# A change to a kernel

A Trainium2 kernel in raw Bass. Each change is traced through the code before it is run; then its result is given, and at the end why.

## The inputs

From the reference program:

~~~python
kernel_name = 'mk_flamingo_gated_d1_seqx_r8_c08eb0'
~~~

The reference program's inputs, by name, type and shape:

~~~text
x: float32 [64, 64, 128]
ctx_512: float32 [64, 64, 64]
g_xattn: float32 [1]
g_ffn: float32 [1]
L0_xattn_Wq: float32 [128, 128]
L0_xattn_bq: float32 [128]
L0_xattn_Wk: float32 [64, 128]
L0_xattn_bk: float32 [128]
L0_xattn_Wv: float32 [64, 128]
L0_xattn_bv: float32 [128]
L0_ffn_Wr: float32 [128, 8]
L0_ffn_br: float32 [8]
L0_ffn_W1: float32 [8, 128, 512]
L0_ffn_W2: float32 [8, 512, 128]
~~~

## The kernel

This version passes the check below. Parts that the changes do not touch are left out, as marked.

~~~python
from contextlib import ExitStack
import concourse.bass as bass
from concourse import mybir
P = 128
F32 = mybir.dt.float32
BF16 = mybir.dt.bfloat16
I32 = mybir.dt.int32
ALU = mybir.AluOpType
ACT = mybir.ActivationFunctionType
AX = mybir.AxisListType
LN_EPS = 1e-5
GT = 4
# ... lines 13 to 18 left out
SHIFT, RSTD, SCALE, TOKEN, ROW = 128, 129, 130, 131, 132
def after(eng, s, g, each=1):
    if g >= 0:
        eng.wait_ge(s, (g + 1) * each)
def attention_moe(nc, x, ctx_in, g_xattn, g_ffn, Wq, bq, Wk, bk, Wv, bv, Wr, br, W1, W2, out):
    B, S, D = x.shape
    KD = ctx_in.shape[2]
    KA = KD + 1
    E, _, F = W1.shape
# ... lines 28 to 30 left out
    XW = E + D
    VW = XW + 1
    N = B * S
    TILES = N // P
    NG = TILES // GT
    FC = F // P
    H = P // 2
    FULL = (N - E * (P - 1)) // P + 1
    HALVES = (N - FULL * P + E * (H - 1)) // H
    PAIRS = HALVES - HALVES // 2
# ... lines 41 to 51 stand in the diff
    BATCH_AT = {first: i for i, (_, first, _) in enumerate(BATCHES)}
# ... lines 53 to 61 stand in the diff
    assert (FULL, HALVES) == (25, 21) and PAIRS == PAIRED + 1
    assert D == P and S == 64 and KD == 64 and GT * P == 512 and NG == 8 and F == 512
    assert (E - 1) * REGION // P + 1 < 256
# ... lines 65 to 69 left out
    with ExitStack() as stack:
# ... lines 71 to 74 left out
        def bank(name, n=1):
            return stack.enter_context(nc.psum_tensor(name, [P, n, 512], F32))
        x_all = sb("x_all", [P, TILES, XW])
# ... lines 78 to 82 left out
        wvg_sb = sb("wvg_sb", [KA, VW])
# ... lines 84 to 90 left out
        before = sb("before", [P, P], BF16)
# ... lines 92 to 103 left out
        rows = sb("rows", [P, TILES, E + ROW])
# ... lines 105 to 110 left out
        ctxT = [sb(f"ctxT_{i}", [KA, GT // 2, 2, 2, S]) for i in range(3)]
# ... lines 112 to 114 left out
        probsT = [sb(f"probsT_{i}", [P, GT // 2, P]) for i in range(2)]
        values = [sb(f"values_{i}", [P, GT, VW]) for i in range(2)]
        inv_sum = sb("inv_sum", [P, 2, GT // 2, 1])
# ... lines 118 to 135 left out
        weights_at = sb("weights_at", [1, FULL + HALVES], I32)
        tile_at = sb("tile_at", [1, FULL + HALVES], I32)
        counts = sb("counts", [1, E])
        count_up = [sb(f"count_up_{s}", [1, E], I32) for s in range(len(STAGES))]
# ... lines 140 to 143 left out
        taken = [sb(f"taken_{s}", [1, E + 1]) for s in range(len(STAGES))]
# ... lines 145 to 165 left out
        tok = [sb(f"tok_{j}", [P, ROW]) for j in range(FFN_TILES)]
        tokn = [sb(f"tokn_{i}", [P, D]) for i in range(2)]
        toknT = [sb(f"toknT_{i}", [P, P]) for i in range(DEEP)]
        w1_now = [sb(f"w1_now_{i}", [P, F]) for i in range(DEEP)]
# ... lines 170 to 187 stand in the diff
        wvgT_ps, wvgr_ps = banks_o[:, 1, 0:KA], banks_o[0:KA, 1, P:P + E]
        repeats_ps = bank_s[:, 0:STAGE_TILES[LAST_STAGE][1] - STAGE_TILES[LAST_STAGE][0]]
        tT_ps = bank_x[:, 0:P]
        h_ps = [bank_q, banks_v[:, 0, :], banks_v[:, 1, :], bank_p]
        y_ps = [banks_o[:, 0, 0:D], banks_o[:, 1, 0:D]]
# ... lines 193 to 214 left out
        xnT_done, ctxT_done, qT_done, scores_done, probsT_done, v_done, attn_done, routeT_done, prefix_done = (
            sem("xnT_done"), sem("ctxT_done"), sem("qT_done"), sem("scores_done"), sem("probsT_done"),
            sem("v_done"), sem("attn_done"), sem("routeT_done"), sem("prefix_done"))
        max_done, x_routed, sums_done, x2_ready, bn2, aggregated2, ln2_stats = (
            sem("max_done"), sem("x_routed"), sem("sums_done"), sem("x2_ready"),
            sem("bn2"), sem("aggregated2"), sem("ln2_stats"))
        rstd2_ready = sem("rstd2_ready")
        scaled_done, logits_ready, routing, onehot_ready, summed, place_done, placed = (
            sem("scaled_done"), sem("logits_ready"), sem("routing"), sem("onehot_ready"), sem("summed"),
            sem("place_done"), sem("placed"))
        ROUTING = 5
        scattered = [sem(f"scattered{s}") for s in range(len(STAGES))]
        pads_ready, guards_written = sem("pads_ready"), sem("guards_written")
        counts_done, counts_copied, table_step, table_ready = (
            sem("counts_done"), sem("counts_copied"), sem("table_step"), sem("table_ready"))
        starts_ready, repeats_ready, repeats_done, skip_ready = (
            sem("starts_ready"), sem("repeats_ready"), sem("repeats_done"), sem("skip_ready"))
        tok_in = [sem(f"tok_in{j}") for j in range(FFN_TILES)]
# ... lines 233 to 238 left out
        def live(g):
            return 0 <= g < NG
        def parts(j):
            return P if j < FULL + PAIRED else H
        def loads(j):
            return 32 if FULL <= j < FULL + PAIRED else 16
        def x_of(g, t):
            return x_all[:, g * GT + t, E:XW]
        def group(g):
            return slice(g * GT, (g + 1) * GT)
# ... lines 249 to 255 stand in the diff
            return (3, 3) if g == 0 else (2, 2) if g < 2 else (0, GT) if g < 4 else (0, 2) if g < NG - 1 else (0, 0)
        def normed(g, engine):
# ... lines 258 to 260 left out
        def _(sp):
            def load_x(g):
                sp.dma_start(x_all[:, group(g), E:XW], x_tok[:, group(g), :]).then_inc(x_in[g], 16)
# ... lines 264 to 266 left out
            sp.dma_start(x_all[:, 0:half, E:XW], x_tok[:, 0:half, :]).then_inc(x_in[0], 16)
            sp.dma_start(x_all[:, half:GT, E:XW], x_tok[:, half:GT, :]).then_inc(x_in0_rest, 16)
# ... lines 269 to 288 left out
            def load_tiles(first, n):
                for u, r in enumerate(at_regs[0:n]):
                    at = sp.snap(r, min_val=0, max_val=E * REGION - P)
                    sp.dma_start(tok[first + u][:], scratch[bass.ds(at, P), :]).then_inc(tok_in[first + u], 16)
            for s in range(LAST_STAGE):
                sp.wait_ge(table_ready, s + 1)
                for stage, first, n in BATCHES:
# ... lines 296 to 302 left out
            def load_half(p, h, r):
                at = sp.snap(r, min_val=0, max_val=E * REGION - H)
                sp.dma_start(tok[FULL + p][h * H:h * H + H, :], scratch[bass.ds(at, H), :]).then_inc(tok_in[FULL + p], 16)
            def load_w2_second(p, r):
                at = sp.snap(r, min_val=0, max_val=(E - 1) * F)
# ... lines 308 to 312 left out
            for first, n in PAIR_BATCHES:
                seconds = min(n, PAIRED - first)
                at = FULL + PAIRS + first
# ... lines 316 to 323 left out
            sp.wait_ge(tok_out, 16 * FFN_TILES)
        @block.gpsimd
        def _(pool):
# ... lines 327 to 359 left out
            def normalise_one(g, t):
                pool.wait_ge(rstd1_ready, g + 1)
                after(pool, xnT_done, g - NORMED)
                at = g * GT + t
# ... lines 364 to 369 left out
            nc.gpsimd.iota(rows[:, :, E + TOKEN:E + ROW].bitcast(I32), [[P, TILES]], base=0, channel_multiplier=1
# ... lines 371 to 386 left out
            for s in range(1, len(STAGES)):
# ... lines 388 to 400 left out
            def scatter_rows(g, t):
                nc.gpsimd.indirect_dma_start(
                    out=scratch, out_offset=bass.IndirectOffsetOnAxis(ap=row_at[:, g * GT + t:g * GT + t + 1], axis=0),
                    in_=rows[:, g * GT + t, E:E + ROW], in_offset=None
# ... lines 405 to 410 left out
            def scatter_tile(j):
                pool.wait_ge(y_added, j + 1)
                n = parts(j)
                at = tok[j][:, TOKEN:ROW].bitcast(I32) if j < FULL else token_at[0:n, j - FULL:j - FULL + 1]
                nc.gpsimd.indirect_dma_start(
                    out=out_tok, out_offset=bass.IndirectOffsetOnAxis(ap=at, axis=0),
                    in_=tok[j][0:n, 0:D], in_offset=None, bounds_check=N - 1, oob_is_err=False).then_inc(tok_out, 16)
# ... lines 418 to 426 stand in the diff
                scatter_rows(g, t)
                if at in RSTD2_AT:
# ... lines 429 to 435 stand in the diff
            act.dma_start(wk_sb[0:KD, :], Wk).then_inc(fold_w_in, 16)
            act.dma_start(wk_sb[KD:KA, :], bk.rearrange("(a d) -> a d", a=1)).then_inc(fold_w_in, 16)
# ... lines 438 to 443 left out
            def experts_of(i):
                stage, first, n = BATCHES[i]
# ... lines 446 to 449 left out
            def copy_w1(j):
                after(act, h_done, j - DEEP)
                nc.scalar.copy(w1_now[j % DEEP][:], w1_sb[:, bass.ds(w_at[j], F)]).then_inc(w1_copied, 1)
            def normalise(g):
                act.wait_ge(rstd1_ready, g + 1)
                after(act, xnT_done, g - NORMED)
                for t in range(norm_split(g)[1], GT):
                    at = g * GT + t
                    nc.scalar.activation(xn[g % NORMED][:, t, :], x_of(g, t), ACT.Identity, scale=mv1[:, at, 2:3]
                                         ).then_inc(xn_ready_act, 1)
            def copy_xnT(g):
                act.wait_ge(xnT_done, g + 1)
                after(act, qT_done, g - 2)
                nc.scalar.copy(xnT[g % 2][:], bank_x).then_inc(xnT_copied, 1)
            def copy_ctxT(g):
                act.wait_ge(ctxT_done, g + 1)
                after(act, scores_done, g - 3)
                after(act, v_done, g - 3)
# ... lines 468 to 470 left out
            def copy_qT(g):
                act.wait_ge(qT_done, g + 1)
                after(act, scores_done, g - 2)
                after(act, routeT_done, g - 2)
                nc.scalar.activation(qT[g % 2][:], bank_q[0:QR, :], ACT.Identity, bias=bqk_sb[:, 0:1]
                                     ).then_inc(qT_copied, 1)
            def copy_v(g):
                act.wait_ge(v_done, g + 1)
                after(act, attn_done, g - 2)
                nc.scalar.copy(values[g % 2][:].rearrange("p (b t) c -> p b t c", b=2), v_ps).then_inc(v_copied, 1)
            def copy_probsT(g):
                act.wait_ge(probsT_done, g + 1)
                after(act, attn_done, g - 2)
                nc.scalar.copy(probsT[g % 2][:], pT_ps).then_inc(probsT_copied, 1)
            def exp_scores(g):
                after(act, probsT_done, g - 2)
# ... lines 487 to 491 left out
            def tanh_logits(g):
                act.wait_ge(logits_ready, g + 1)
                after(act, onehot_ready, g - 2)
                nc.scalar.activation(tanh_half[g % 2][:], logits[g % 2][:], ACT.Tanh, scale=0.5).then_inc(tanh_ready, 1)
            def normalise_tile(j):
                if j > 0 and j in BATCH_AT:
                    experts_of(BATCH_AT[j])
                if j < FFN_TILES:
                    n = parts(j)
                    act.wait_ge(tok_in[j], loads(j))
                    after(act, toknT_done, j - 2)
                    nc.scalar.activation(tokn[j % 2][0:n, :], tok[j][0:n, 0:D], ACT.Identity, bias=tok[j][0:n, SHIFT:RSTD],
                                         scale=tok[j][0:n, RSTD:SCALE]).then_inc(tokn_ready, 1)
            def gelu(j):
                act.wait_ge(h_done, j + 1)
                after(act, y_done, j - DEEP)
# ... lines 508 to 522 left out
            copy_qT(0)
            copy_ctxT(1)
            normalise(1)
            for k in range(NG):
# ... lines 527 to 532 left out
                else:
                    if live(k + 2):
# ... lines 535 to 546 stand in the diff
                if k == 1:
                    tanh_logits(0)
                if live(k + 3):
# ... lines 550 to 553 left out
            copy_w1(0)
            normalise_tile(0)
# ... lines 556 to 561 stand in the diff
                    copy_w1(2)
# ... lines 563 to 571 stand in the diff
            def stats1_of(g, first=0, end=GT):
                dve.wait_ge(x_in[g], 16)
                for t in range(g * GT + first, g * GT + end):
                    last = nc.vector.bn_stats(stats1[:, t, :], x_all[:, t, E:XW])
# ... lines 576 to 590 left out
            def normalise(g):
                dve.wait_ge(rstd1_ready, g + 1)
                for t in range(0, norm_split(g)[0]):
                    at = g * GT + t
                    nc.vector.tensor_scalar(xn[g % NORMED][:, t, :], x_of(g, t), mv1[:, at, 2:3], None, ALU.mult
                                            ).then_inc(xn_ready_dve, 1)
            def std1(g):
                var, rstd, std = (mv1[:, group(g), c:c + 1] for c in (1, 2, 3))
                dve.wait_ge(rstd1_ready, g + 1)
                nc.vector.tensor_tensor(std, var, rstd, ALU.mult).then_inc(std1_ready, 1)
# ... lines 601 to 612 left out
            def scale_weights():
                dve.wait_ge(value_w_in, 32)
                dve.wait_ge(gates_ready, 1)
                nc.vector.tensor_scalar(wvg_sb[:, E:XW], wv_sb[:], tanh_gates[0:KA, 0:1], None, ALU.mult
                                        ).then_inc(wvg_scaled, 1)
                nc.vector.tensor_scalar(half_gate[:], tanh_gates[:, 1:2], 0.5, None, ALU.mult)
                nc.vector.memset(wvg_sb[0:KD, XW:VW], 0.0)
                nc.vector.memset(wvg_sb[KD:KA, XW:VW], 1.0).then_inc(wvg_ones, 1)
# ... lines 621 to 626 left out
            def row_maxima(g):
                dve.wait_ge(scores_done, g + 1)
                after(dve, probs_ready, g - 2)
                nc.vector.tensor_reduce(minus_max[g % 2][:], s_ps, AX.X, ALU.max, negate=True).then_inc(max_done, 1)
            wide = [P, GT, E]
            def route_x(g):
                dve.wait_ge(routeT_done, g + 1)
                dve.wait_ge(std1_ready, g + 1)
                nc.vector.tensor_tensor(x_all[:, group(g), 0:E], l1_ps[:, :, 0:E], mv1[:, group(g), 3:4].broadcast_to(wide),
                                        ALU.mult).then_inc(x_routed, 1)
            def place_of_group(g):
                dve.wait_ge(prefix_done, g + 1)
                nc.vector.tensor_tensor(place_of[:], prefix_ps(g), onehot[g % 2][:], ALU.mult).then_inc(place_done, 1)
            def place_rows(g):
                dve.wait_ge(place_done, g + 1)
                with nc.allow_low_precision(reason="whole numbers below 2**24 are exact"):
                    nc.vector.tensor_reduce(row_at[:, group(g)], place_of[:], AX.X, ALU.add).then_inc(placed, 1)
            def scale_logits(g):
                dve.wait_ge(rstd2_ready, g + 1)
                nc.vector.tensor_tensor(scaled[:], rows[:, group(g), 0:E], column(g, RSTD).broadcast_to(wide), ALU.mult
                                        ).then_inc(scaled_done, 1)
                nc.vector.scalar_tensor_tensor(out=column(g, SHIFT), in0=column(g, SHIFT), scalar=-1.0,
                                               in1=column(g, RSTD), op0=ALU.mult, op1=ALU.mult)
            def bias_logits(g):
                dve.wait_ge(scaled_done, g + 1)
                after(dve, tanh_ready, g - 2)
                nc.vector.tensor_tensor(logits[g % 2][:], scaled[:], br_sb[:].unsqueeze(1).broadcast_to(wide), ALU.add
# ... lines 654 to 664 stand in the diff
                dve.wait_ge(sums_done, g + 1)
            def residual_last(g):
                residual(g, GT - 1).then_inc(x2_ready, 1)
                dve.wait_ge(x2_ready, g + 1)
            def bn_stats2(g, t):
                return nc.vector.bn_stats(stats2[:, t, :], rows[:, g * GT + t, E:XW])
            def bn_aggr2(g, t):
                return nc.vector.bn_aggr(rows[:, g * GT + t, E + SHIFT:E + SCALE], stats2[:, t, :])
            def choose(c, step):
                if not live(c):
# ... lines 675 to 691 left out
                if step == 4:
                    after(dve, prefix_done, c - 2)
# ... lines 694 to 698 left out
                if step == 6:
                    after(dve, prefix_done, c - 1)
                    nc.vector.tensor_tensor(so_far[(c + 1) % 2][:], so_far[c % 2][:], group_sum[:], ALU.add
                                            ).then_inc(summed, 1)
            def stats2_of(s, t):
                if live(s):
                    last = bn_stats2(s, t)
                    if t == GT - 1:
                        last.then_inc(bn2, 1)
            def aggregate2(s, t):
                if live(s):
                    dve.wait_ge(bn2, s + 1)
                    last = bn_aggr2(s, t)
                    if t == GT - 1:
                        last.then_inc(aggregated2, 1)
            def variance2(s):
                if live(s):
                    dve.wait_ge(aggregated2, s + 1)
                    nc.vector.tensor_scalar(column(s, RSTD), column(s, RSTD), LN_EPS, None, ALU.add
                                            ).then_inc(ln2_stats, 1)
# ... lines 719 to 745 left out
            def copy_counts(s):
                dve.wait_ge(counts_done, s + 1)
                dve.wait_ge(prefix_done, STAGES[s][0])
                if s == COUNT_STAGE:
                    nc.vector.tensor_copy(counts[:], cnt_ps[s][0:1, :])
                    nc.vector.tensor_scalar(count_up[LAST_STAGE][:], cnt_ps[s][0:1, :], float(H - 1), None, ALU.add)
                nc.vector.tensor_copy(count_up[s][:], cnt_ps[s][0:1, :]).then_inc(counts_copied, 1)
            def count_tiles(s):
                dve.wait_ge(table_consts, 1)
                dve.wait_ge(counts_copied, min(s, COUNT_STAGE) + 1)
                link(nc.vector.tensor_scalar(n_tiles[:], count_up[s][:], 6 if s == LAST_STAGE else 7, None,
                                             ALU.logical_shift_right))
            def count_left(s):
                linked()
                nc.vector.tensor_tensor(taken_step[:], taken[s][:, 1:E + 1], taken[s][:, 0:E], ALU.subtract)
                link(nc.vector.scalar_tensor_tensor(out=left[:], in0=taken[s][:, 0:E],
                                                    scalar=-2.0 if s == LAST_STAGE else -1.0, in1=n_tiles[:],
                                                    op0=ALU.mult, op1=ALU.add))
            def sum_tiles(s):
                linked()
                nc.vector.tensor_scalar(region_step[:], taken_step[:], float(P), float(REGION), ALU.mult, ALU.add)
                link(nc.vector.tensor_tensor_scan(end_tile[:, 1:E + 1], ones_e[:], left[:], 0.0, ALU.mult, ALU.add))
            def pass_experts(s):
# ... lines 769 to 779 left out
            def move_rows(s):
                tiles = STAGE_TILES[s][1] - STAGE_TILES[s][0]
                deep = [1, tiles, E]
                linked()
                nc.vector.tensor_reduce(expert[:, 0:tiles], passed[:, 0:tiles, :], AX.X, ALU.add)
                link(nc.vector.tensor_tensor(moved[:, 0:tiles, :], passed[:, 0:tiles, :],
                                             row_step[:].unsqueeze(1).broadcast_to(deep), ALU.mult))
            def place_tiles(s):
# ... lines 788 to 799 left out
            def cap_ends(s):
                linked()
                link(nc.vector.tensor_scalar(end_capped[:], end_tile[:], float(STAGE_TILES[s][1] - STAGE_TILES[s][0]),
                                             None, ALU.min))
            def take_now(s):
                linked()
                link(nc.vector.tensor_tensor(taken_now[:], end_capped[:, 1:E + 1], end_capped[:, 0:E], ALU.subtract))
            def take_tiles(s):
                linked()
                link(nc.vector.tensor_tensor(taken[s + 1][:, 0:E], taken[s][:, 0:E], taken_now[:], ALU.add))
# ... lines 810 to 854 left out
            def experts_of_seconds(first):
                n, at = SECOND_AT[first], FULL + PAIRS + first
# ... lines 857 to 865 left out
            def copy_transposed(j):
                if j < FFN_TILES:
                    n = parts(j)
                    dve.wait_ge(toknT_done, j + 1)
                    after(dve, h_done, j - DEEP)
                    nc.vector.tensor_copy(toknT[j % DEEP][:, 0:n], tT_ps[:, 0:n]).then_inc(toknT_copied, 1)
# ... lines 872 to 895 left out
            for k in range(NG):
                if k < 4:
                    std1(k)
                if k == 1:
                    sums(0)
                    sums_ready(0)
                    residual(0, 0)
                    residual(0, 1)
                    route_x(1)
                    row_maxima(1)
                    residual(0, 2)
                    residual_last(0)
# ... lines 908 to 910 left out
                    scale_logits(0)
                    variance1(6)
                    bias_logits(0)
                    continue
                if k == 2:
                    sums(1)
                    choose(0, 0)
                    row_maxima(2)
                    choose(0, 1)
                    route_x(2)
                    choose(0, 2)
                    sums_ready(1)
                    residual(1, 0)
                    choose(0, 3)
                    residual(1, 1)
                    choose(0, 4)
                    residual(1, 2)
                    choose(0, 5)
                    place_of_group(0)
                    residual_last(1)
                    place_rows(0)
                    choose(0, 6)
                    for t in range(GT):
                        stats2_of(1, t)
                    for t in range(GT):
                        aggregate2(1, t)
                    variance2(1)
                    stats1_of(7, 0, 2)
                    continue
                if k == 0:
                    row_maxima(0)
                    fold_value_weights()
                    route_x(0)
# ... lines 944 to 948 left out
                    aggregate1(4)
                    variance1(4)
# ... lines 951 to 1135 stand in the diff
                if j == 14:
                    place_tiles(5)
                    shift_last_tiles()
                    halve_row_numbers()
                copy_w1_second(j + 3 - FULL)
                mask_repeats(j + 1)
                if j + 4 - FULL in SECOND_AT:
                    experts_of_seconds(j + 4 - FULL)
        @block.tensor
        def _(pe):
            def keep_busy(n, at):
                for _ in range(n):
                    nc.tensor.matmul(at, filler[:, 0:P], filler[:], start=True, stop=True)
# ... lines 1149 to 1156 left out
            def transpose_xn(g):
                if g > 0:
                    after(pe, ctxT_copied, min(g, NG - 1))
                for t in range(GT):
                    xn_of(g, t)
                    last = nc.tensor.transpose(bank_x[:, t * P:(t + 1) * P], xn[g % NORMED][:, t, :], ident[:])
                last.then_inc(xnT_done, 1)
            def transpose_ctx(g):
                pe.wait_ge(ctx_in_sem[g], 16)
                pe.wait_ge(ctx_ones, 1 if g < 2 else 2)
                after(pe, xnT_copied, g - 1)
# ... lines 1168 to 1170 left out
            def project(g):
# ... lines 1172 to 1174 left out
                after(pe, qT_copied, g - 1)
                after(pe, x_routed, g - 1)
                nc.tensor.matmul(bank_q[0:QR, :], wqk_sb[:], xnT[g % 2][:], start=True, stop=True).then_inc(qT_done, 1)
            def scores(g):
                pe.wait_ge(qT_copied, g + 1)
                pe.wait_ge(ctxT_copied, g + 1)
                after(pe, probs_ready, g - 1)
                for t in range(GT):
                    for b in range(2):
                        cols = slice(t * P + b * S, t * P + b * S + S)
                        last = nc.tensor.matmul(s_ps[b * S:b * S + S, t, :], qT[g % 2][0:KA, cols],
# ... lines 1186 to 1188 left out
            def project_values(g):
                pe.wait_ge(ctxT_copied, g + 1)
                after(pe, v_copied, g - 1)
# ... lines 1192 to 1194 left out
                                                wvg_sb[:], start=True, stop=True)
                last.then_inc(v_done, 1)
# ... lines 1197 to 1203 stand in the diff
                last.then_inc(probsT_done, 1)
# ... lines 1205 to 1217 stand in the diff
                pe.wait_ge(qT_copied, g + 1)
                for t in range(GT):
                    last = nc.tensor.transpose(l1_ps[:, t, :], qT[g % 2][WR_AT:QR, t * P:(t + 1) * P],
                                               ident[WR_AT:QR, WR_AT:QR])
                last.then_inc(routeT_done, 1)
            def count_groups(s, g=NG):
                groups = STAGES[s][0]
                pe.wait_ge(summed, groups)
                after(pe, x2_ready, g - 1)
                nc.tensor.matmul(cnt_ps[s], ones_b[:], so_far[groups % 2][:], start=True, stop=True
                                 ).then_inc(counts_done, 1)
            def prefix(g):
                pe.wait_ge(onehot_ready, g + 1)
                after(pe, summed, g - 1)
# ... lines 1232 to 1242 left out
            def experts_of(i):
                stage, first, n = BATCHES[i]
# ... lines 1245 to 1248 left out
            def transpose_tile(j):
                if j < FFN_TILES:
                    pe.wait_ge(tokn_ready, j + 1)
                    after(pe, toknT_copied, j - 1)
                    if j < FULL:
# ... lines 1254 to 1259 left out
            def up_pair(j):
                p = j - FULL
# ... lines 1262 to 1283 left out
            def up(j):
                if j < FFN_TILES:
                    pe.wait_ge(toknT_copied, j + 1)
                    pe.wait_ge(w1_copied, j + 1)
                    after(pe, gelu_done, j - DEEP)
                    if j >= FULL:
# ... lines 1290 to 1296 left out
            def down(j):
                pe.wait_ge(gelu_done, j + 1)
                after(pe, y_added, j - 2)
                if j >= FULL:
# ... lines 1301 to 1307 left out
            keep_busy(8, bank_s)
# ... lines 1309 to 1314 left out
            keep_busy(2, bank_s)
# ... lines 1316 to 1325 left out
            project(0)
            transpose_ctx(1)
            pe.wait_ge(wvg_scaled, 1)
# ... lines 1329 to 1335 stand in the diff
                    pe.wait_ge(wvgT_copied, 1)
                    nc.tensor.matmul(wvgr_ps, wvgT_sb[:], wqk_sb[:, WR_AT:WR_END], start=True, stop=True
# ... lines 1338 to 1341 left out
                    project_values(0)
                    transpose_probs(0)
                    transpose_ctx(2)
# ... lines 1345 to 1373 stand in the diff
            keep_busy(2, bank_x)
            transpose_tile(0)
            transpose_tile(1)
# ... lines 1377 to 1385 stand in the diff
                down(j)
                if j == STAGE_TILES[LAST_STAGE][0] - 4:
                    pe.wait_ge(repeats_ready, 1)
                    pe.wait_ge(placed, NG)
                    pe.wait_ge(counts_copied, COUNT_STAGE + 1)
# ... lines 1391 to 1406 stand in the diff
    import numpy as _np
    import concourse.bacc as _bacc
# ... lines 1409 to 1421 left out
~~~

## The check

Each version is built for the chip and then run in the instruction-level simulator with its race detector on. The run must end, and the outputs must be finite and agree with the reference within bounds. A version can fail by a data race, a semaphore race, a deadlock, NaN or inf, wrong values, a read of memory that it has not written, or a refusal by the build. The simulator fills memory that was never written with NaN and refuses most reads of bytes that still belong to an earlier tile.

## Change 1, to the kernel above

~~~diff
--- before.py
+++ after.py
@@ -41,11 +41,11 @@
     PAIRED = HALVES // 2
     FFN_TILES = FULL + PAIRS
     REGION = N + P
-    STAGES = [(NG - 5, 5), (NG - 4, 9), (NG - 3, 13), (NG - 1, 21), (NG, FULL), (NG, FULL + HALVES)]
+    STAGES = [(NG - 5, 5), (NG - 4, 9), (NG - 3, 13), (NG - 2, 17), (NG, FULL), (NG, FULL + HALVES)]
     STAGE_TILES = [(0 if s == 0 else STAGES[s - 1][1], t) for s, (_, t) in enumerate(STAGES)]
     STAGE_OF_GROUP = [min(s for s, (groups, _) in enumerate(STAGES) if g < groups) for g in range(NG)]
     STAGE_AT = {groups: s for s, (groups, _) in enumerate(STAGES)}
-    BATCHES = [(0, 0, 5), (1, 5, 4), (2, 9, 4), (3, 13, 4), (3, 17, 4),
+    BATCHES = [(0, 0, 5), (1, 5, 4), (2, 9, 4), (3, 13, 4), (4, 17, 4),
                (4, 21, 4), (5, 25, 4), (5, 29, 4), (5, 33, 3)]
     PAIR_BATCHES = [(0, 4), (4, 4), (8, 3)]
     SECOND_AT = {0: 4, 4: 3, 7: 3}
@@ -53,9 +53,8 @@
     BATCH_MIDDLE = {first + n // 2: i for i, (_, first, n) in enumerate(BATCHES)}
     LAST_STAGE = len(STAGES) - 1
     COUNT_STAGE = LAST_STAGE - 1
-    RSTD2_AT = {0: 1, 3: 2, 5: 3, 8: 4, 11: 5, 17: 6, 23: 7}
+    RSTD2_AT = {0: 1, 3: 2, 5: 3, 11: 4, 15: 5, 17: 6, 21: 7}
     RSTD1_AT = 3
-    EARLY_RESULTS = 4
     MOST = max(t1 - t0 for t0, t1 in STAGE_TILES)
     assert all(groups * GT * P - E * (P - 1) > (t - 1) * P for groups, t in STAGES[:-1])
     assert sum(n for _, _, n in BATCHES) == FFN_TILES and max(n for _, _, n in BATCHES) <= RING
@@ -170,18 +169,20 @@
         hT = [sb(f"hT_{i}", [P, F]) for i in range(DEEP)]
         w1_second = [sb(f"w1_second_{i}", [P, F]) for i in range(SECONDS)]
         w2_second = [sb(f"w2_second_{p}", [P, FC * D]) for p in range(PAIRED)]
-        bank_x, bank_q, bank_s, bank_p = (bank("bank_x")[:, 0, :], bank("bank_q")[:, 0, :],
-                                          bank("bank_s")[:, 0, :], bank("bank_p")[:, 0, :])
+        bank_x, bank_q = bank("bank_x")[:, 0, :], bank("bank_q")[:, 0, :]
+        banks_sp = bank("banks_sp", 2)
+        bank_s, bank_p = banks_sp[:, 0, :], banks_sp[:, 1, :]
         banks_v, banks_o = bank("banks_v", 2), bank("banks_o", 2)
         s_ps = bank_s[:, 0:GT * S].rearrange("p (t k) -> p t k", t=GT)
         pT_ps = bank_p[:, 0:GT * S].rearrange("k (p q) -> k p q", q=P)
         l1_ps = bank_q[:, 0:P].rearrange("p (t r) -> p t r", t=GT)
         v_ps = banks_v[:, :, 0:2 * VW].rearrange("p b (t c) -> p b t c", c=VW)
         o_ps = banks_o[:, :, 0:2 * VW].rearrange("p b (t c) -> p b t c", c=VW)
-        pf_ps = [b[:, GT * S:GT * (S + E)].rearrange("p (t e) -> p t e", t=GT) for b in (bank_p, bank_s)]
+        last_o_ps = banks_sp[:, :, 0:2 * VW].rearrange("p b (t c) -> p b t c", c=VW)
+        pf_ps = [b[:, 2 * VW:2 * VW + GT * E].rearrange("p (t e) -> p t e", t=GT) for b in (bank_p, bank_s)]
         cnt_ps = [b[:, c:c + E] for b, c in ((banks_o[:, 0, :], 2 * VW), (banks_o[:, 0, :], 2 * VW + E),
-                                             (banks_o[:, 0, :], 2 * VW + 2 * E),
-                                             (bank_s, GT * (S + E)), (bank_s, GT * (S + E) + E))]
+                                             (bank_s, 2 * VW + GT * E), (bank_s, 2 * VW + GT * E + E),
+                                             (bank_s, 2 * VW + GT * E + 2 * E))]
         wT_ps, wkT_ps = bank_p[:, 0:D], bank_p[:, D:D + KA + 1]
         gates_ps = banks_v[:, 1, 0:2]
         wqk_ps, bqk_ps, wr_ps = banks_v[:, 0, 0:KA], banks_v[0:KA, 0, KA:KA + 1], banks_o[:, 0, 0:E]
@@ -249,7 +250,9 @@
         def column(g, c):
             return rows[:, group(g), E + c:E + c + 1]
         def prefix_ps(g):
-            return pf_ps[0 if g < NG - 3 else 1]
+            return pf_ps[0 if g < NG - 4 else 1]
+        def attended(g):
+            return o_ps if g < NG - 1 else last_o_ps
         def ctx_bank(g):
             return bank_q if g == 0 else bank_x
         def norm_split(g):
@@ -418,9 +421,6 @@
             pool.wait_ge(ids_ready, 1)
             for at in range(NG * GT):
                 g, t = divmod(at, GT)
-                if at == (NG - 1) * GT:
-                    for j in range(EARLY_RESULTS):
-                        scatter_tile(j)
                 if t == 0:
                     pool.wait_ge(rstd2_ready, g + 1)
                     pool.wait_ge(placed, g + 1)
@@ -429,7 +429,7 @@
                     rstd2(RSTD2_AT[at])
                 if at == RSTD1_AT:
                     rstd1(NG - 1)
-            for j in range(EARLY_RESULTS, FFN_TILES):
+            for j in range(FFN_TILES):
                 scatter_tile(j)
         @block.scalar
         def _(act):
@@ -535,12 +535,12 @@
                         copy_ctxT(k + 2)
                     if 2 < k < NG - 2:
                         tanh_logits(k - 2)
+                    if k == NG - 2:
+                        copy_qT(k + 1)
                     copy_v(k)
-                    if k >= NG - 2:
-                        tanh_logits(k - 2)
                 if k > 0:
                     copy_probsT(k)
-                if live(k + 1):
+                if live(k + 1) and k != NG - 2:
                     copy_qT(k + 1)
                 if live(k + 2):
                     copy_xnT(k + 2)
@@ -556,6 +556,7 @@
             normalise_tile(1)
             copy_w1(1)
             normalise_tile(2)
+            tanh_logits(NG - 4)
             for j in range(FFN_TILES):
                 gelu(j)
                 if j == 0:
@@ -563,9 +564,11 @@
                 normalise_tile(j + 3)
                 if j + 3 < FFN_TILES:
                     copy_w1(j + 3)
-                if j == 1:
+                if j == 2:
+                    tanh_logits(NG - 3)
+                if j == 5:
                     tanh_logits(NG - 2)
-                if j == 6:
+                if j == 7:
                     tanh_logits(NG - 1)
         @block.vector
         def _(dve):
@@ -654,11 +657,11 @@
                                         ).then_inc(logits_ready, 1)
             def sums(g):
                 dve.wait_ge(attn_done, g + 1)
-                nc.vector.reciprocal(inv_sum[:], o_ps[:, :, :, XW:VW]).then_inc(sums_done, 1)
+                nc.vector.reciprocal(inv_sum[:], attended(g)[:, :, :, XW:VW]).then_inc(sums_done, 1)
             def residual(g, t):
                 at = g * GT + t
                 return nc.vector.scalar_tensor_tensor(
-                    out=rows[:, at, 0:XW], in0=o_ps[:, t % 2, t // 2, 0:XW], scalar=inv_sum[:, t % 2, t // 2, :],
+                    out=rows[:, at, 0:XW], in0=attended(g)[:, t % 2, t // 2, 0:XW], scalar=inv_sum[:, t % 2, t // 2, :],
                     in1=x_all[:, at, :], op0=ALU.mult, op1=ALU.add)
             def sums_ready(g):
                 dve.wait_ge(x_routed, g + 1)
@@ -951,185 +954,221 @@
                     aggregate1(5)
                     variance1(5)
                     continue
-                c, last = k - 2, k == NG - 1
+                if k == NG - 2:
+                    sums(k - 1)
+                    choose(3, 5)
+                    route_x(k)
+                    sums_ready(k - 1)
+                    residual(k - 1, 0)
+                    choose(3, 6)
+                    row_maxima(k)
+                    copy_counts(0)
+                    residual(k - 1, 1)
+                    count_tiles(0)
+                    place_of_group(3)
+                    residual(k - 1, 2)
+                    count_left(0)
+                    place_rows(3)
+                    sum_tiles(0)
+                    residual_last(k - 1)
+                    std1(k + 1)
+                    pass_experts(0)
+                    stats2_of(k - 1, 0)
+                    move_rows(0)
+                    stats2_of(k - 1, 1)
+                    place_tiles(0)
+                    stats2_of(k - 1, 2)
+                    cap_ends(0)
+                    continue
+                if k == NG - 1:
+                    row_maxima(k)
+                    take_now(0)
+                    stats2_of(k - 2, 3)
+                    take_tiles(0)
+                    aggregate2(k - 2, 0)
+                    aggregate2(k - 2, 1)
+                    aggregate2(k - 2, 2)
+                    aggregate2(k - 2, 3)
+                    sums(k - 1)
+                    variance2(k - 2)
+                    dve.wait_ge(sums_done, k)
+                    residual(k - 1, 0)
+                    residual(k - 1, 1)
+                    scale_logits(4)
+                    route_x(k)
+                    residual(k - 1, 2)
+                    bias_logits(4)
+                    residual_last(k - 1)
+                    copy_counts(1)
+                    stats2_of(k - 1, 0)
+                    count_tiles(1)
+                    stats2_of(k - 1, 1)
+                    count_left(1)
+                    stats2_of(k - 1, 2)
+                    sum_tiles(1)
+                    stats2_of(k - 1, 3)
+                    continue
+                c = k - 2
                 sums(k - 1)
                 if k > 3:
                     choose(c - 1, 5)
                 route_x(k)
                 sums_ready(k - 1)
-                if k == 3 or last:
+                if k == 3:
                     row_maxima(k)
-                if last:
-                    place_tiles(0)
-                    place_of_group(k - 3)
                 residual(k - 1, 0)
                 if k > 3:
                     choose(c - 1, 6)
-                if k == NG - 2:
-                    copy_counts(0)
-                if last:
-                    scale_logits(c)
                 residual(k - 1, 1)
-                if k > 3 and not last:
+                if k > 3:
                     row_maxima(k)
-                if k == NG - 2:
-                    count_tiles(0)
-                if last:
-                    bias_logits(c)
-                if k > 3 and not last:
                     place_of_group(k - 3)
                 residual(k - 1, 2)
-                if k == NG - 2:
-                    count_left(0)
                 if k > 3:
                     place_rows(k - 3)
-                if not last:
-                    scale_logits(c)
-                if k == NG - 2:
-                    sum_tiles(0)
-                if last:
-                    copy_counts(1)
+                scale_logits(c)
                 residual_last(k - 1)
-                if last:
-                    cap_ends(0)
-                else:
-                    bias_logits(c)
-                if live(k + 1):
-                    std1(k + 1)
+                bias_logits(c)
+                std1(k + 1)
                 if k == 3:
                     stats1_of(7, 2, GT)
-                if k == NG - 2:
-                    pass_experts(0)
                 stats2_of(k - 1, 0)
-                if last:
-                    take_now(0)
                 stats2_of(k - 1, 1)
-                if k == NG - 2:
-                    move_rows(0)
-                if last:
-                    take_tiles(0)
                 stats2_of(k - 1, 2)
                 choose(c, 0)
                 stats2_of(k - 1, 3)
                 choose(c, 1)
                 aggregate2(k - 1, 0)
                 aggregate2(k - 1, 1)
-                if not last:
-                    aggregate2(k - 1, 2)
+                aggregate2(k - 1, 2)
                 choose(c, 2)
-                if last:
-                    count_tiles(1)
-                    aggregate2(k - 1, 2)
                 aggregate2(k - 1, 3)
-                if last:
-                    count_left(1)
                 choose(c, 3)
-                if last:
-                    sum_tiles(1)
-                    copy_transposed(0)
-                    sums(NG - 1)
                 variance2(k - 1)
                 choose(c, 4)
                 if k == 3:
                     aggregate1(7)
                     variance1(7)
+            sums(NG - 1)
+            pass_experts(1)
             sums_ready(NG - 1)
+            copy_transposed(0)
             residual(NG - 1, 0)
-            choose(NG - 3, 5)
+            move_rows(1)
+            copy_transposed(1)
             residual(NG - 1, 1)
-            copy_transposed(1)
-            choose(NG - 3, 6)
+            place_tiles(1)
             residual(NG - 1, 2)
-            pass_experts(1)
-            copy_counts(2)
+            copy_transposed(2)
             residual_last(NG - 1)
-            move_rows(1)
-            copy_transposed(2)
-            place_tiles(1)
-            place_of_group(NG - 3)
-            scale_logits(NG - 2)
-            place_rows(NG - 3)
-            bias_logits(NG - 2)
-            stats2_of(NG - 1, 0)
             cap_ends(1)
+            choose(4, 0)
+            take_now(1)
+            choose(4, 1)
+            take_tiles(1)
             for j in range(FFN_TILES):
                 residual2(j)
                 copy_transposed(j + 3)
                 if j == 0:
-                    stats2_of(NG - 1, 1)
-                    take_now(1)
-                    stats2_of(NG - 1, 2)
-                    take_tiles(1)
-                    stats2_of(NG - 1, 3)
+                    choose(4, 2)
+                    aggregate2(6, 0)
+                    aggregate2(6, 1)
+                    choose(4, 3)
+                    aggregate2(6, 2)
+                    aggregate2(6, 3)
+                    choose(4, 4)
+                    variance2(6)
+                    choose(4, 5)
+                    scale_logits(5)
+                    choose(4, 6)
+                    bias_logits(5)
+                if j == 1:
+                    stats2_of(7, 0)
+                    stats2_of(7, 1)
+                    stats2_of(7, 2)
+                    stats2_of(7, 3)
+                if j == 2:
+                    place_of_group(4)
+                    aggregate2(7, 0)
+                    aggregate2(7, 1)
+                    place_rows(4)
+                    copy_counts(2)
+                    aggregate2(7, 2)
                     count_tiles(2)
-                if j == 1:
-                    choose(NG - 2, 0)
-                    aggregate2(NG - 1, 0)
-                    aggregate2(NG - 1, 1)
-                    choose(NG - 2, 1)
+                    aggregate2(7, 3)
                     count_left(2)
-                    aggregate2(NG - 1, 2)
-                    choose(NG - 2, 2)
+                    choose(5, 0)
+                    variance2(7)
+                    choose(5, 1)
+                if j == 3:
                     sum_tiles(2)
-                    aggregate2(NG - 1, 3)
-                    choose(NG - 2, 3)
+                    choose(5, 2)
                     pass_experts(2)
-                if j == 2:
-                    choose(NG - 2, 4)
-                    variance2(NG - 1)
+                    choose(5, 3)
                     move_rows(2)
-                    choose(NG - 2, 5)
+                    choose(5, 4)
                     place_tiles(2)
-                    choose(NG - 2, 6)
-                if j == 3:
+                    choose(5, 5)
+                if j == 4:
                     cap_ends(2)
+                    choose(5, 6)
                     take_now(2)
+                    scale_logits(6)
                     take_tiles(2)
-                if j == 4:
-                    place_of_group(NG - 2)
-                    place_rows(NG - 2)
+                    bias_logits(6)
+                if j == 5:
+                    place_of_group(5)
+                    place_rows(5)
                     copy_counts(3)
                     count_tiles(3)
-                if j == 5:
+                if j == 6:
+                    choose(6, 0)
                     count_left(3)
+                    choose(6, 1)
                     sum_tiles(3)
-                    scale_logits(NG - 1)
+                    choose(6, 2)
                     pass_experts(3)
-                    bias_logits(NG - 1)
-                if j == 6:
+                    choose(6, 3)
                     move_rows(3)
+                    choose(6, 4)
+                    scale_logits(7)
+                    choose(6, 5)
+                if j == 7:
                     place_tiles(3)
-                if j == 7:
-                    choose(NG - 1, 0)
+                    bias_logits(7)
+                    choose(6, 6)
                     cap_ends(3)
-                    choose(NG - 1, 1)
+                if j == 8:
+                    place_of_group(6)
                     take_now(3)
-                    choose(NG - 1, 2)
+                    choose(7, 0)
+                    place_rows(6)
                     take_tiles(3)
-                    choose(NG - 1, 3)
-                if j == 8:
-                    choose(NG - 1, 4)
-                    choose(NG - 1, 5)
-                    choose(NG - 1, 6)
+                    choose(7, 1)
+                    choose(7, 2)
+                    choose(7, 3)
+                    choose(7, 4)
+                    choose(7, 5)
+                    choose(7, 6)
                 if j == 10:
-                    place_of_group(NG - 1)
-                    place_rows(NG - 1)
+                    place_of_group(7)
+                    place_rows(7)
                     copy_counts(4)
-                if j == 11:
                     count_tiles(4)
                     count_left(4)
+                if j == 11:
                     sum_tiles(4)
                     pass_experts(4)
-                if j == 12:
                     move_rows(4)
                     place_tiles(4)
+                if j == 12:
                     cap_ends(4)
                     take_now(4)
                     take_tiles(4)
                     count_tiles(5)
-                if j == 13:
                     count_left(5)
                     sum_tiles(5)
+                if j == 13:
                     pass_experts(5)
                     move_rows(5)
                     find_last_rows()
@@ -1197,7 +1236,7 @@
             def transpose_probs(g):
                 pe.wait_ge(probs_ready, g + 1)
                 after(pe, probsT_copied, g - 1)
-                after(pe, place_done, 0 if g == 2 else g - 3)
+                after(pe, place_done, 0 if g == 2 else min(g - 3, 3))
                 for p in range(GT // 2):
                     last = nc.tensor.transpose(pT_ps[:, p, :], probs[g % 2][:, 2 * p:2 * p + 2, :].rearrange("q t k -> q (t k)"),
                                                ident[:])
@@ -1205,13 +1244,14 @@
             def attend(g):
                 pe.wait_ge(probsT_copied, g + 1)
                 pe.wait_ge(v_copied, g + 1)
-                after(pe, x2_ready, g - 1)
-                if g - 3 in STAGE_AT and g > 5:
-                    pe.wait_ge(counts_copied, STAGE_AT[g - 3] + 1)
+                if g < NG - 1:
+                    after(pe, x2_ready, g - 1)
+                if g == NG - 2:
+                    pe.wait_ge(counts_copied, 1)
                 for p in range(GT // 2):
                     for t, b in ((0, 0), (1, 1), (0, 1), (1, 0)):
                         keys, queries = slice(t * S, t * S + S), slice(b * S, b * S + S)
-                        last = nc.tensor.matmul(o_ps[queries, t, p, :], probsT[g % 2][keys, p, queries],
+                        last = nc.tensor.matmul(attended(g)[queries, t, p, :], probsT[g % 2][keys, p, queries],
                                                 values[g % 2][keys, 2 * p + b, :], start=True, stop=True)
                 last.then_inc(attn_done, 1)
             def transpose_route(g):
@@ -1329,7 +1369,7 @@
             nc.tensor.transpose(wvgT_ps, wvg_sb[:, E:XW], ident[0:KA, 0:KA]).then_inc(wvgT_done, 1)
             keep_busy(2, bank_s)
             pe.wait_ge(consts_ready, 1)
-            for k in range(NG):
+            for k in range(NG - 2):
                 scores(k)
                 if k == 0:
                     transpose_route(0)
@@ -1345,29 +1385,35 @@
                 else:
                     if k > 3:
                         prefix(k - 3)
-                    if live(k + 2):
-                        transpose_ctx(k + 2)
+                    transpose_ctx(k + 2)
                     project_values(k)
                 if k == 2:
                     prefix(0)
-                if live(k + 1):
-                    project(k + 1)
-                if k == NG - 1:
-                    keep_busy(3, bank_x)
+                project(k + 1)
                 if k > 0:
                     transpose_probs(k)
                 else:
                     attend(0)
-                if live(k + 2):
-                    transpose_xn(k + 2)
-                if k == NG - 1:
-                    keep_busy(4, bank_x)
+                transpose_xn(k + 2)
                 if k - 2 in STAGE_AT and k > 4:
                     count_groups(STAGE_AT[k - 2], k)
                 if k > 0:
                     attend(k)
-                if live(k + 1):
-                    transpose_route(k + 1)
+                transpose_route(k + 1)
+            before_last, last_group = NG - 2, NG - 1
+            scores(before_last)
+            project(last_group)
+            prefix(before_last - 3)
+            project_values(before_last)
+            transpose_probs(before_last)
+            scores(last_group)
+            project_values(last_group)
+            count_groups(1, before_last)
+            attend(before_last)
+            transpose_route(last_group)
+            transpose_probs(last_group)
+            keep_busy(2, bank_x)
+            attend(last_group)
             experts_of(0)
             pe.wait_ge(expert_w_in, 16 * 2)
             pe.wait_ge(place_done, NG - 4)
@@ -1377,9 +1423,8 @@
             up(0)
             transpose_tile(2)
             up(1)
-            prefix(NG - 3)
-            pe.wait_ge(x2_ready, NG)
-            pe.wait_ge(counts_copied, 3)
+            pe.wait_ge(x2_ready, NG - 1)
+            pe.wait_ge(counts_copied, 2)
             for j in range(FFN_TILES):
                 if j in BATCH_MIDDLE and BATCH_MIDDLE[j] + 1 < len(BATCHES):
                     experts_of(BATCH_MIDDLE[j] + 1)
@@ -1391,16 +1436,25 @@
                     nc.tensor.matmul(repeats_ps, ones_row[:], repeats[:, 0:STAGE_TILES[LAST_STAGE][1] - STAGE_TILES[LAST_STAGE][0]],
                                      start=True, stop=True).then_inc(repeats_done, 1)
                 transpose_tile(j + 3)
+                if j == 1:
+                    pe.wait_ge(x2_ready, NG)
                 up(j + 2)
-                if j == 3:
-                    pe.wait_ge(placed, NG - 2)
-                    count_groups(COUNT_STAGE - 1)
-                    prefix(NG - 2)
+                if j == 1:
+                    prefix(4)
+                    count_groups(2)
+                if j == 4:
+                    pe.wait_ge(placed, 5)
+                    pe.wait_ge(counts_copied, 3)
+                    prefix(5)
+                    count_groups(3)
+                if j == 7:
+                    pe.wait_ge(placed, 6)
+                    pe.wait_ge(counts_copied, 4)
+                    prefix(6)
                 if j == 9:
-                    pe.wait_ge(placed, NG - 1)
-                    pe.wait_ge(counts_copied, COUNT_STAGE)
-                    count_groups(COUNT_STAGE)
-                    prefix(NG - 1)
+                    pe.wait_ge(placed, 7)
+                    prefix(7)
+                    count_groups(4)
 _INS = ["x", "ctx_512", "g_xattn", "g_ffn", "L0_xattn_Wq", "L0_xattn_bq", "L0_xattn_Wk", "L0_xattn_bk",
         "L0_xattn_Wv", "L0_xattn_bv", "L0_ffn_Wr", "L0_ffn_br", "L0_ffn_W1", "L0_ffn_W2"]
 def kernel(**inputs):
~~~

### Trace

1. Hunks in order.
- STAGES: stage 3 becomes (6, 17). BATCHES: tiles 17–20 move to stage 4.
- RSTD2_AT moves groups 4, 5 and 7. EARLY_RESULTS and its early `scatter_tile` calls go.
- PSUM: `banks_sp` (2 banks) replaces separate `bank_s` and `bank_p`. `last_o_ps` overlays it, `pf_ps` starts at 2*VW, and `cnt_ps[2..4]` lie in `bank_s`.
- `prefix_ps` uses `bank_p` for g<4, else `bank_s`. `attended(7)` is `last_o_ps`.
- DVE: k=6 and k=7 are rewritten, as are the FFN insertions at j=0..13.
- PE: the last two groups are unrolled; the `attend` and `transpose_probs` waits change; prefix and count positions move.

2. Shapes. FULL=25 with N=4096 gives E=8, so XW=136, VW=137 and 2*VW=274. `pf_ps` is columns 274:306 and the counts in `bank_s` are 306:330, all below 512. Banks: x 1, q 1, sp 2, v 2, o 2, which is 8. The stage assert: 3 groups 520>512; 4: 1032>1024; 5: 1544>1536; 6: 2056>2048. All hold. The batches still sum to 36, and MOST stays at 21 from the last stage.

3. Does `attend(7)` overwrite live data in `bank_s` or `bank_p`? The scores of group 7 are read by `row_maxima(7)` and then exp; `transpose_probs(7)` waits `probs_ready` 8, so both reads are over. `pT_ps` is read by `copy_probsT(7)`, and `attend` waits `probsT_copied` 8. `place_of_group(3)` reads `bank_p`; `transpose_probs(6)` waits `place_done` min(3,3)+1=4. Free on all three sides.

4. Who keeps later writers out of `last_o_ps`? `up(3)` writes `h_ps[3]`, which is `bank_p`; `prefix(4)` writes `bank_s`. Both follow `pe.wait_ge(x2_ready, NG)` at j==1, and `residual_last(7)` raises that. `up(0)` to `up(2)` use `bank_q` and `banks_v`. `up(0)` against `route_x(7)` on `bank_q`: `up(0)` waits `toknT_copied` 1, and `copy_transposed(0)` follows `sums_ready(7)`, which waits `x_routed` 8. Ordered.

5. `banks_o`. `count_groups(0,5)` waits `x2_ready` 5 and precedes `attend(5)`. `copy_counts(0)` follows `sums(5)`, which waits `attn_done` 6. `count_groups(1,6)` waits `x2_ready` 6, behind `copy_counts(0)` on the DVE; `attend(6)` follows. `copy_counts(1)` follows `sums(6)`. `down(0)` comes after `x2_ready` 7 and `counts_copied` 2. No overlap.

6. At k=7 `sums_ready(6)` shrinks to `dve.wait_ge(sums_done, k)`, losing the `x_routed` 7 wait. `residual(6,0)` reads `x_all[..., 0:E]` from `route_x(6)`, and the Trainium skill on VectorE says queue order alone does not make such a read safe. Is another path there? `project(7)` does `after(pe, x_routed, g - 1)`, so ≥7; `scores(7)` follows it on PE; `row_maxima(7)` waits `scores_done` 8 before the residual. The write is complete by then.

7. Suspicion: `prefix(4)` is now followed at once by `count_groups(2)` in the same bank, while `place_of_group(4)` waits only `prefix_done` 5. The Trainium skill on PSUM makes a TensorE write against a VectorE read in one bank and quadrant a collision whatever the columns. `count_groups(2)` waits `summed` 5, already raised at DVE j=0, so that gives no order. But `place_of_group(4)` sits at DVE j==2 behind `residual2(2)`. Its body is left out; it consumes `y_ps` of tile 2, so it needs `y_done` from `down(2)`, which PE issues at j=2, after both j=1 matmuls. The skill's TensorE page says matmuls complete in program order, so the count is finished.

8. The same pattern at the others: `prefix(5)` and `count_groups(3)` at PE j=4, read at DVE j==5 behind `down(5)`; `prefix(7)` and `count_groups(4)` at PE j=9, read at DVE j==10 behind `down(10)`. `prefix(6)` at j=7 has no count beside it. In the other direction, `prefix(5)` waits `placed` 5 and `counts_copied` 3; `prefix(6)` waits 6 and 4; `prefix(7)` waits `placed` 7. `repeats_ps` waits `placed` 8 and `counts_copied` 5. Every DVE read is fenced.

9. `so_far` slots. `count_groups(2)` reads slot 1, overwritten by `choose(6,6)`, which waits `prefix_done` 6, after `prefix(5)`. `count_groups(3)` reads slot 0, overwritten by `choose(7,6)` after `prefix(6)`. `count_groups(1)` reads slot 0, overwritten by `choose(5,6)` after `prefix(4)`. `count_groups(0)` reads slot 1, overwritten by `choose(4,6)` after `prefix(3)`. The slot is always read first.

10. Deadlock around the unrolled groups. `project(7)` needs `x_routed` 7, from `route_x(6)` after `sums(5)`. `copy_qT(7)` needs `project(7)`, then `copy_v(6)` needs `project_values(6)`; PE issues them in that order. `prefix(3)` needs `choose(3,4)`, at the end of DVE k=5. `transpose_probs(6)` needs `place_of_group(3)`, which needs only `prefix(3)`. `scores(7)` needs `probs_ready` 7; the exact position of `exp_scores` is left out, but its group 6 call must already precede `copy_probsT(6)`. No cycle in the printed lines.

11. Deadlock in the FFN. `tanh_logits(4)` needs `bias_logits(4)` (DVE k=7), whose rstd2(4) runs at Pool at=11, needing `placed` 3. `scale_logits(5)` at j=0 needs rstd2(5) at at=15, `placed` 4 from k=6. rstd2(6) at 17 needs `placed` 5 (j=2), used at j=4. rstd2(7) at 21 needs `placed` 6 (j=5), used at j=6.
`choose(5,0)` at j=2 needs tanh(5) after `gelu(2)` and `normalise_tile(5)`; stage 1 tables precede the loop. `choose(6,0)` at j=6 needs tanh(6) at ACT j=5. `choose(7,0)` at j=8 needs tanh(7) at ACT j=7. `choose(7,6)` needs `prefix(6)` at PE j=7. Each producer is earlier.

12. Table availability. Tile 9 (stage 2) is first normalised at ACT j=6; `place_tiles(2)` is at j=3 and group 4 is placed at j=2. Tile 13 at ACT j=10: `place_tiles(3)` at j=7, group 5 placed at j=5. Tile 17 at ACT j=14: `place_tiles(4)` at j=11, all groups placed at j=10. PE `experts_of(4)` falls at j=15. In time. The stage-dependent SP wait on `scattered` is left out.

13. Reused DVE buffers. `stats2` for group 6 is written after group 5's four aggregates, and for group 7 at j=1 after group 6's at j=0. `place_of`, `scaled` and `onehot[g%2]` are read by their old group before rewriting (`place_of_group(5)` at j=5, `choose(7,4)` at j=8). Tanh indices run 0..7 once each. Without the early result scatters, every `scatter_tile` still runs once in order, as `y_added` expects.

14. Weighing. No fault appears in the printed lines. The riskiest new access is the group 7 attention result laid over `banks_sp`, closed by `probs_ready` 8, `probsT_copied` 8 and `place_done` 4 before it and by `x2_ready` NG after it. Next is prefix before count in `bank_s`, closed by the `down(j)` dependence. The remaining risk is in left-out lines. The forecast is a pass.

Verdict before the run: it passes the check (chance of passing: 81 in 100).

### Result

The version passed the check. It also gave the right result on a Trainium2 chip.

## Why change 1 passed

A near version failed with a data race:

~~~text
PsumBankConflict: PSUM bank conflict (core 0): PE WRITE(banks_sp) and the earlier DVE READ(banks_sp) both use PSUM bank 3, partitions 0-31, and nothing orders them: the earlier instruction is DVE instruction #236 and engine PE is only synchronized with DVE instructions through #232.
Prior Instruction I-2022 : DVE TensorTensor wait:S[prefix_done]>=4 out=[dt.float32@place_of_set:[[32, 128], [1, 32]]] in=[dt.float32@banks_sp_set+786:[[1024, 128], [1, 32]], dt.bfloat16@onehot_1_set:[[32, 128], [1, 32]]] op=AluOpType.mult  update:S[place_done]++1
[cut]
~~~

From that version to this one (the hunks that bear on the fault; 6 others are left out):

~~~diff
--- before.py
+++ after.py
@@ -1238,5 +1237,5 @@
                 pe.wait_ge(probs_ready, g + 1)
                 after(pe, probsT_copied, g - 1)
-                after(pe, place_done, 0 if g == 2 else min(g - 3, 2))
+                after(pe, place_done, 0 if g == 2 else min(g - 3, 3))
                 for p in range(GT // 2):
                     last = nc.tensor.transpose(pT_ps[:, p, :], probs[g % 2][:, 2 * p:2 * p + 2, :].rearrange("q t k -> q (t k)"),
~~~

The tightest place is `bank_p` at group 6. `prefix(3)` writes columns 274:306 of it and `place_of_group(3)` reads them on VectorE. On TensorE, `transpose_probs(6)` then writes columns 0:256 of the same bank. What orders them is `after(pe, place_done, 0 if g == 2 else min(g - 3, 3))`, which waits for 3 + 1 = 4, the increment of `place_of_group(3)`.

The near version had `min(g - 3, 2)`, so groups 6 and 7 waited only for 3. Its message names that read: `wait:S[prefix_done]>=4`, offset 786 = 512 + 274, hence `bank_p`, the second bank of `banks_sp`. The PE instruction is not printed; `transpose_probs(6)` is likely. Counting back from #236 over `count_tiles(0)`, `residual(5, 1)` and `copy_counts(0)` puts #232 at `row_maxima(6)`, which `probs_ready` 7 covers through the exponentials.

The deciding rule is in the message and on the PSUM skill page: two engines in one bank and quadrant must be ordered, even on disjoint columns.

The new overlay, group 7's output over both banks, is held by `probs_ready` 8, `probsT_copied` 8 and that same wait before it, and by `pe.wait_ge(x2_ready, NG)` after it.

The trace in hindsight. The forecast was right. Step 3 decided it: it recounted min(3,3)+1=4 and tied it to `place_of_group(3)`, the read in the near version's message.

Step 10 is loose: "which needs only `prefix(3)`" is false for an in-order queue. That instruction also stands behind `sums(5)`, `row_maxima(6)` and `copy_counts(0)`, so it needs `attn_done` 6, `scores_done` 7 and `counts_done` 1 as well. All are issued on TensorE before `transpose_probs(6)`, so no cycle follows.

Steps 7 and 8 rest on the left-out body of `residual2`. A printed wait serves too: `copy_transposed(5)` waits `toknT_done` 6, from a transpose issued after the j == 1 count.

Steps 10 and 12 rest partly on left-out lines; the passing run settles those doubts for the simulator, and the chip run gave the right result.

To carry over. When a change moves the last reader of a shared PSUM bank or caps a wait index, recompute the awaited count for each late group and match it to the exact read that must finish, even where the columns are disjoint.
